# Transformer blocks with gated feed-forward, linear attention and causal biased softmax attention

A Trainium2 kernel in raw Bass, and a series of changes to it. Each change is traced through the code, then its result is given.

Each engine has a `Lane`, a list of instructions in program order, and every marked entry adds 1 to that lane's semaphore; an entry waits on the (semaphore, count) pairs in its `after` list. Many buffers in SBUF and the banks in PSUM are `Slot` objects, mostly handed out by `Ring`, and `take()` returns the waits left in `free` by the last user. `attn1` runs 16 units, four sequences of four 128-row query tiles. For each unit, the tensor engine computes scores into PSUM, `add_bias` puts them into `F`, `mlp` adds a Gelu network over the heads and masks, and `window` does the exponents, transposes and value products while scoring the next unit. `project_out` then turns the result in two halves through `TP` slots and adds its product to `x`, with its later steps run from `fill` during the next unit.

## The inputs

The reference program's inputs, by name, type and shape:

~~~text
L0_attn_x: float32 [4, 512, 128]
L0_attn_W_qkv: float32 [128, 3072]
L0_attn_RF: float32 [16, 64, 64]
L0_attn_W_out: float32 [1024, 128]
L0_attn_b_out: float32 [128]
L0_ffn_w_gate: float32 [16, 128]
L0_ffn_w1_e: float32 [16, 64, 128]
L0_ffn_w3_e: float32 [16, 64, 128]
L0_ffn_w2_e: float32 [16, 128, 64]
L0_ffn_w1_s: float32 [128, 128]
L0_ffn_w3_s: float32 [128, 128]
L0_ffn_w2_s: float32 [128, 128]
L1_attn_w_qkv: float32 [128, 3072]
L1_attn_w_o: float32 [1024, 128]
L1_attn_log_p: float32 [16, 1, 1]
L1_attn_log_a: float32 [16, 1, 1]
L1_attn_w1: float32 [32, 32]
L1_attn_b1: float32 [32]
L1_attn_w2: float32 [32, 16]
L1_attn_b2: float32 [16]
L1_ffn_Wg: float32 [128, 512]
L1_ffn_bg: float32 [512]
L1_ffn_Wu: float32 [128, 512]
L1_ffn_bu: float32 [512]
L1_ffn_Wd: float32 [512, 128]
L1_ffn_bd: float32 [128]
L1_ffn_Wq: float32 [128, 512]
L1_ffn_keys: float32 [4, 64, 2, 64]
L1_ffn_down_embed: float32 [512, 128]
L1_ffn_up_embed: float32 [512, 128]
~~~

## The kernel

This version passes the check below. Parts that the changes do not touch are left out, as marked.

~~~python
from contextlib import ExitStack
from concourse import bass, mybir
F32 = mybir.dt.float32
F16 = mybir.dt.float16
BF16 = mybir.dt.bfloat16
ALU = mybir.AluOpType
ACT = mybir.ActivationFunctionType
AX_X = mybir.AxisListType.X
class Lane:
    def __init__(self, sem):
        self.sem = sem
        self.items = []
        self.n = 0
    def add(self, fn, after=(), mark=True):
        self.items.append((fn, tuple(after), mark))
        if mark:
            self.n += 1
        return (self.sem, self.n)
    def issue(self, eng):
        seen = {}
        for fn, after, mark in self.items:
            for sem, value in after:
                if seen.get(sem.name, 0) < value:
                    eng.wait_ge(sem, value)
                    seen[sem.name] = value
            ins = fn(eng)
            if mark:
                ins.then_inc(self.sem, 1)
class Slot:
    def __init__(self, ap):
        self.ap = ap
        self.free = []
    def take(self):
        waits, self.free = self.free, []
        return waits
class Ring:
    def __init__(self, slots):
        self.slots = slots
        self.i = 0
    def next(self):
        s = self.slots[self.i % len(self.slots)]
        self.i += 1
        return s
def build(nc, t, out):
    with ExitStack() as ctx:
        def sb(name, shape, dt=F32):
            return ctx.enter_context(nc.sbuf_tensor(name, shape, dt))
        def sem(name):
            return ctx.enter_context(nc.semaphore(name))
        pe, act, dve, pool, sp = (Lane(sem(n)) for n in ("s_pe", "s_act", "s_dve", "s_pool", "s_sp"))
        PS = [Slot(ctx.enter_context(nc.psum_tensor(f"ps{i}", [128, 512], F32))) for i in range(8)]
# ... lines 52 to 57 left out
        tri = sb("tri", [128, 4, 4])
        small = sb("small", [128, 1024])
        park = sb("park", [128, 4096])
        def half(a, n):
            return park[:, a:a + n // 2].bitcast(F16)
# ... lines 63 to 66 left out
        parked = nc.dram_tensor("parked", (128, 3072), F32, kind="Internal").ap()
# ... lines 68 to 84 left out
        def r0(n, dt=F32):
            nonlocal o
            w = n if dt == F32 else n // 2
            v = reg0[:, o:o + w]
            o += w
            return v if dt == F32 else v.bitcast(dt)
        w13_h, w13_l = r0(2304, F16), r0(2304, F16)
        w2 = r0(1152).rearrange("p (b n) -> p b n", b=9)
# ... lines 93 to 100 left out
        NW = 24608
        work = sb("work", [128, NW])
        def wk(a, n, dt=F32):
            assert a + n <= NW
            v = work[:, a:a + n]
            return v if dt == F32 else v.bitcast(dt)
        ctb = wk(23000, 1024, BF16)[0:48, :]
        def mm(o_, l, r, start, stop, after=(), mark=False):
            return pe.add(lambda e: e.matmul(o_, l, r, start=start, stop=stop), after, mark)
        def tp(o_, i_, ident, after=(), mark=False):
            return pe.add(lambda e: e.transpose(o_, i_, ident), after, mark)
        def af(o_, i_, f, after=(), **kw):
            return act.add(lambda e: e.activation(o_, i_, f, **kw), after)
        def tt(lane, o_, a, b, op, after=()):
            return lane.add(lambda e: e.tensor_tensor(o_, a, b, op), after)
        def ts(lane, o_, a, s1, s2, op0, op1=None, after=()):
            if op1 is None:
                return lane.add(lambda e: e.tensor_scalar(o_, a, s1, None, op0), after)
            return lane.add(lambda e: e.tensor_scalar(o_, a, s1, s2, op0, op1), after)
        def stt(o_, a, s, b, op0, op1, after=(), **kw):
            return dve.add(lambda e: e.scalar_tensor_tensor(out=o_, in0=a, scalar=s, in1=b, op0=op0, op1=op1, **kw),
                           after)
        def cp(lane, o_, i_, after=()):
            return lane.add(lambda e: e.tensor_copy(o_, i_), after)
        def red(o_, i_, op, after=()):
            return dve.add(lambda e: e.tensor_reduce(o_, i_, AX_X, op), after)
        def ms(lane, o_, v, after=()):
            return lane.add(lambda e: e.memset(o_, v), after)
        loads = {}
        def load(key, dst, src, after=(), lane=sp):
            if key not in loads:
                loads[key] = [sem(f"l_{key}"), 0]
            s = loads[key]
            s[1] += 16
            sm = s[0]
            lane.add(lambda e: e.dma_start(dst, src).then_inc(sm, 16), after, False)
        def got(key):
            return (loads[key][0], loads[key][1])
# ... lines 139 to 185 left out
        def split(hi, lo, src, after, lane):
            a = af(hi, src, ACT.Copy, after)
            return tt(lane, lo, src, hi, ALU.subtract, [a, *after])
# ... lines 189 to 193 left out
        def fold(dst_h, dst_l, lefts, rights, n, after, ring):
# ... lines 195 to 206 left out
            return done[-1]
        mv = small[:, 0:32].rearrange("p (t s) -> p t s", s=2)
        rs = small[:, 32:96].rearrange("p (k t) -> p k t", t=16)
        bst = small[:, 96:192].rearrange("p (t s) -> p t s", s=6)
        XH = [Slot(park[:, 3072 + 512 * i:3584 + 512 * i].rearrange("p (t d) -> p t d", t=4)) for i in range(2)]
        xh_ring = Ring(XH)
        xt_free = []
        EPS = 1e-5
        def layernorm(x_ready, banks):
            nonlocal xt_free
            xt_wait, xt_free = xt_free, []
            done = []
            ring = Ring(banks)
            for c in range(4):
                r = slice(4 * c, 4 * c + 4)
# ... lines 222 to 249 left out
        def proj_t(o_, wh, wl, c, after, mark=True):
            s_ = slice(512 * c, 512 * c + 512)
            mm(o_, wh, xth[:, s_], True, False, after)
            mm(o_, wh, xtl[:, s_], False, False)
            return mm(o_, wl, xth[:, s_], False, True, mark=mark)
        def proj_n(o_, wh, wl, i, after, mark=True):
            s_ = slice(128 * i, 128 * i + 128)
            mm(o_, xth[:, s_], wh, True, False, after)
            mm(o_, xth[:, s_], wl, False, False)
            return mm(o_, xtl[:, s_], wh, False, True, mark=mark)
        spl = small[:, 192:576].bitcast(BF16).rearrange("p (t k e) -> p t k e", t=16, k=3)
        rem = small[:, 576:832].rearrange("p (t e) -> p t e", t=16)
        ct_free = []
        def spread(src, tiles, after, bk):
# ... lines 264 to 269 left out
            done = []
            for q in range(len(tiles) // 4):
                w = bk.take()
                v = bk.ap[0:48, 0:256].bitcast(BF16)
# ... lines 274 to 283 left out
        def ffn0(x_ready):
            nonlocal ct_free, xt_free
            H = [Slot(wk(4608 * i, 4608).rearrange("p (b n) -> p b n", b=9)) for i in range(2)]
            SG = Ring([Slot(wk(9216 + 512 * i, 512)) for i in range(3)])
            HU = Ring([Slot(wk(10752 + 512 * i, 512)) for i in range(3)])
            xt = layernorm(x_ready, [PS[7], PS[6]])
            G = wk(12288, 1600)
            S = G[:, 0:256].rearrange("p (t e) -> p t e", t=16)
# ... lines 292 to 339 left out
            ct = spread(q2f, list(range(16)), [a], PS[7])
            gr, ur, cr = Ring([PS[0], PS[1]]), Ring([PS[2], PS[3]]), Ring([PS[4], PS[5]])
            x_done = []
            def up(c):
# ... lines 344 to 346 left out
                for b_ in range(9):
# ... lines 348 to 355 left out
                    if b_ == 8:
                        f = tt(dve, hs.ap[:, b_, :], sg.ap, u_.ap[:, :], ALU.mult, [z, mu, *hw, *work_free])
                        sg.free = [f]
                        u_.free = [f]
                    else:
                        k_ = cr.next()
                        mc = mm(k_.ap[:, :], sel[:, b_, :], ctb[:, 512 * c:512 * c + 512], True, True,
                                [ct[c], k_sel, *k_.take()], True)
                        hu = HU.next()
                        y = tt(dve, hu.ap, sg.ap, u_.ap[:, :], ALU.mult, [z, mu, *hu.take(), *work_free])
                        sg.free = [y]
                        u_.free = [y]
                        f = tt(dve, hs.ap[:, b_, :], hu.ap, k_.ap[:, :], ALU.mult, [y, mc, *hw])
                        hu.free = [f]
                        k_.free = [f]
                    done.append(f)
                return done[-1]
            def down(c, h_done):
                bk = PS[6]
                w = bk.take()
                for j in range(4):
                    for b_ in range(9):
                        m = mm(bk.ap[:, 128 * j:128 * j + 128], H[c % 2].ap[:, b_, 128 * j:128 * j + 128], w2[:, b_, :],
                               b_ == 0, b_ == 8, [h_done, got("w2"), *w], j == 3 and b_ == 8)
                H[c % 2].free = [m]
                xv = x[:, 4 * c:4 * c + 4, :].rearrange("p t d -> p (t d)")
# ... lines 382 to 394 left out
        def attn0(x_ready):
            nonlocal ct_free, xt_free
            PK = wk(0, 4096).rearrange("p (t n) -> p t n", t=4)
            VV = wk(4096, 4096).rearrange("p (t n) -> p t n", t=4)
            PQ = wk(8192, 4096).rearrange("p (b n) -> p b n", b=8)
            KVT = wk(12288, 1024).rearrange("p (b n) -> p b n", b=8)
            KW = wk(13312, 1024).rearrange("p (b n) -> p b n", b=8)
            KS = wk(14336, 16).rearrange("p (b n) -> p b n", b=8)
            NR = wk(14352, 64).rearrange("p (t e) -> p t e", t=4)
# ... lines 404 to 406 left out
            x_done = []
            ring = Ring([PS[0], PS[1], PS[2], PS[3]])
            kw_free, kv_free, pk_free, pq_free, nr_free, ks_free = [], [z1], [], [], [], [z1]
            for c in range(4):
# ... lines 411 to 424 left out
                for p in range(8):
# ... lines 426 to 428 left out
                    if p % 2:
                        a = af(PQ[:, p, :], bk.ap[:, :], ACT.Relu, [m, *pq_free, *work_free])
                    else:
                        a = ts(dve, PQ[:, p, :], bk.ap[:, :], 0.0, None, ALU.max, after=[m, *pq_free, *work_free])
                    bk.free = [a]
# ... lines 434 to 436 left out
                for p in range(8):
                    for j in range(4):
                        m = mm(kb.ap[:, p:p + 1], PK[:, j, 128 * p:128 * p + 128], ones[:, 0:1], j == 0, j == 3,
                               [*ev, k_ones, *w], p == 7 and j == 3)
                a = cp(dve, KS[0:64, :, 0], kb.ap[0:64, 0:8], [m, *ks_free])
                ks = cp(dve, KS[64:128, :, 1], kb.ap[64:128, 0:8], [m, *ks_free])
                kb.free = [ks]
                kd = []
                for q in range(2):
                    bk = PS[6 + q]
                    w = bk.take()
                    for u in range(4):
                        p = 4 * q + u
                        for j in range(4):
                            m = mm(bk.ap[:, 128 * u:128 * u + 128], VV[:, j, 128 * p:128 * p + 128],
                                   PK[:, j, 128 * p:128 * p + 128], j == 0, j == 3, [*ev, *evp, *w], u == 3 and j == 3)
                    bv = bk.ap[:, :].rearrange("p (b n) -> p b n", b=4)
                    a = cp(dve, KVT[0:64, 4 * q:4 * q + 4, 0:64], bv[0:64, :, 0:64], [m, *kv_free])
# ... lines 455 to 460 left out
                for j in range(4):
                    for p in range(8):
                        m = mm(nb.ap[:, 16 * j + 2 * p:16 * j + 2 * p + 2], PQ[:, p, 128 * j:128 * j + 128], KS[:, p, :],
                               True, True, [pq[6], pq[7], ks, *w], j == 3 and p == 7)
                ks_free = [m]
                NRf = NR.rearrange("p t e -> p (t e)")
# ... lines 467 to 493 left out
                for j in range(4):
                    o_ = bk.ap[:, 128 * j:128 * j + 128]
                    mm(o_, ones[0:1, :], rows[0:1, 0:128], True, False, [got("f1"), *w])
                    for p in range(8):
                        m = mm(o_, PQ[:, p, 128 * j:128 * j + 128], KW[:, p, :], False, p == 7, [b, *kw],
                               j == 3 and p == 7)
                pq_free = [m]
                kw_free = [m]
# ... lines 502 to 507 left out
        def ffn1(x_ready):
            nonlocal xt_free
            PT = wk(0, 8192).rearrange("p (b n) -> p b n", b=4)
            HF = [Slot(wk(8192 + 4096 * i, 4096).rearrange("p (b n) -> p b n", b=8)) for i in range(2)]
            SG = Ring([Slot(wk(16384 + 512 * i, 512)) for i in range(2)])
            SM = Ring([Slot(wk(17408 + 512 * i, 512)) for i in range(2)])
            DD = Ring([Slot(wk(18432 + 2048 * i, 2048)) for i in range(1)])
            EE = Ring([Slot(wk(20480 + 512 * i, 512)) for i in range(3)])
            PP = Ring([Slot(wk(22016 + 512 * i, 512)) for i in range(2)])
            TK = Ring([Slot(wk(23040 + 400 * i, 400)) for i in range(2)])
            xt = layernorm(x_ready, [PS[7], PS[6]])
            sr, tr = Ring([PS[0], PS[1]]), Ring([PS[2], PS[3]])
            ptd = []
            pend = []
            def back(i, pp, f):
                bk = tr.next()
                w = bk.take()
                for q in range(4):
                    m = tp(bk.ap[:, 128 * q:128 * q + 128], pp.ap[:, 128 * q:128 * q + 128], idf[:, :], [f, *w], q == 3)
                pp.free = [m]
                a = af(PT[:, :, 128 * i:128 * i + 128], bk.ap[:, :].rearrange("p (b n) -> p b n", b=4), ACT.Copy,
                       [m, *work_free])
                bk.free = [a]
                ptd.append(a)
            for i in range(16):
# ... lines 533 to 563 left out
                b = tt(dve, e8, v8, nm.unsqueeze(2).to_broadcast([128, 4, 8]), ALU.add, [n_])
                z = af(tk.ap[:, 352:384], tk.ap[:, 352:384], ACT.Exp, [b])
                es = []
                for h_ in range(4):
                    ee = EE.next()
                    y = af(ee.ap, dd.ap[:, 512 * h_:512 * h_ + 512], ACT.Exp, [dh[h_], n_, *ee.take(), *work_free],
                           bias=nm[:, h_:h_ + 1])
                    es.append((ee, y))
# ... lines 572 to 580 left out
                    elif h_ < 3:
                        p_ = stt(pp.ap, ee.ap, zz[:, h_:h_ + 1], pp.ap, ALU.mult, ALU.add, [f, p_])
                    else:
                        p_ = stt(pp.ap, ee.ap, zz[:, h_:h_ + 1], pp.ap, ALU.mult, ALU.add, [f, p_], accum_out=acc)
                    ee.free = [p_]
# ... lines 586 to 589 left out
                pend.append((i, pp, f))
                if len(pend) > 1:
                    back(*pend.pop(0))
            back(*pend.pop(0))
            gr, ur = Ring([PS[0], PS[1]]), Ring([PS[4], PS[5]])
            x_done = []
            def up(c):
# ... lines 597 to 622 left out
            def down(c, h_done):
                bk = PS[6]
                w = bk.take()
                for j in range(4):
                    o_ = bk.ap[:, 128 * j:128 * j + 128]
                    mm(o_, ones[0:1, :], rows[0:1, 128:256], True, False, [got("f1"), k_ones, *w])
                    for b_ in range(8):
                        m = mm(o_, HF[c % 2].ap[:, b_, 128 * j:128 * j + 128], wdue[:, b_, :], False, b_ == 7,
                               [h_done, k_fold1], j == 3 and b_ == 7)
                HF[c % 2].free = [m]
                xv = x[:, 4 * c:4 * c + 4, :].rearrange("p t d -> p (t d)")
# ... lines 634 to 645 left out
        def tables1(w):
            w = [*w, got("a1"), got("dst")]
            kt, dn, w1d, w1k = (scr[:, a:b] for a, b in ((0, 640), (640, 1152), (1152, 1280), (1280, 1408)))
            z = af(pa[:, 0:2], pa[:, 0:2], ACT.Exp, w)
            z = af(pab[:, :, :], pab[:, :, :], ACT.Exp, w)
            z = af(pa[:, 0:2], pa[:, 0:2], ACT.Ln, [z], bias=1.0)
            z = af(pab[:, :, :], pab[:, :, :], ACT.Ln, [z], bias=1.0)
# ... lines 653 to 676 left out
            return [*done, k2]
        def attn1(x_ready):
            nonlocal xt_free
            FA = wk(0, 8192)
            QH, QL, KH, KL = (wk(8192 + 2048 * i, 2048, F16).rearrange("p (b n) -> p b n", b=8) for i in range(4))
            vx = scr[:, :].bitcast(F16).rearrange("p (i s h d) -> p i s h d", i=2, s=2, h=16)
            VX = [(vx[:, i, 0], vx[:, i, 1]) for i in range(2)]
            VX += [tuple(wk(16384 + 1040 * i + 520 * j, 520, F16).rearrange("p (h d) -> p h d", h=16)
                         for j in range(2)) for i in range(2)]
            TB = Ring([Slot(wk(18464 + 256 * i, 256, F16)) for i in range(4)])
            HL = Ring([Slot(v.rearrange("p (g s n) -> p g s n", g=8, s=2))
                       for v in (wk(19488, 512, F16), wk(20000, 512, F16), half(3072, 1024), half(3584, 1024))])
            GB = Ring([Slot(wk(20512 + 512 * i, 512)) for i in range(4)])
            PB = Ring([Slot(park[:, 512 * i:512 * i + 512]) for i in range(4)])
            TP = Ring([Slot(v) for v in (wk(22560, 512, F16), half(2048, 1024), half(2560, 1024))])
            mxc = wk(23072, 256).rearrange("p (h q) -> p h q", h=16)
            OO = wk(23584, 1024)
            dummy = small[:, 864:865]
            z0 = [ms(dve, dummy, 0.0)]
            mx = small[:, 832:848]
            rd = small[:, 848:864]
            xt = layernorm(x_ready, [PS[7], PS[6]])
            for v in VX:
                ms(dve, v[0][:, :, 64:65], 1.0, work_free)
                v1 = ms(dve, v[1][:, :, 64:65], 0.0, work_free)
            qk_ring = Ring([PS[0], PS[1]])
            tr = Ring([PS[2], PS[3]])
            gr = Ring([PS[4], PS[5]])
            pv_ring = Ring([PS[6], PS[7], PS[5]])
            sc_ring = Ring([PS[4], PS[0], PS[1]])
            wf = [*work_free, *tabs]
            for b_ in PB.slots + HL.slots + TP.slots + GB.slots:
                b_.free = [*xt, *x_ready[3], *wf]
            ident = idf[:, :]
            st = {"qt": [], "vx": [], "oo": [], "mx": [], "mc": [], "v": None, "q": {}, "f": [[]] * 16}
            x_done = [[] for _ in range(4)]
            def project_qk(c, b0, b1, turning, on):
                def step(p, off, hi, lo, b0, b1, lane):
                    n = off + 128 * p
                    m0 = proj_t(b0.ap[:, :], wa_h[:, n:n + 128], wa_l[:, n:n + 128], c, [xt[c], *k_wa, *b0.take()])
                    n += 1024
                    m1 = proj_t(b1.ap[:, :], wa_h[:, n:n + 128], wa_l[:, n:n + 128], c, b1.take())
                    ra, rb = turning.next(), turning.next()
                    a = tt(dve, ra.ap, b0.ap[:, :], cs[:, 0, :], ALU.mult, [m0, got("a1"), *ra.take()])
                    b = tt(dve, rb.ap, b1.ap[:, :], cs[:, 1, :], ALU.mult, [m1, *rb.take()])
                    b0.free = [a]
                    b1.free = [b]
                    q_ = tt(pool, ra.ap, ra.ap, rb.ap, ALU.add, [a, b])
                    rb.free = [q_]
                    h = af(hi[:, p, :], ra.ap, ACT.Copy, [q_, *st["qt"], *wf])
                    l = tt(lane, lo[:, p, :], ra.ap, hi[:, p, :], ALU.subtract, [h, q_, *st["qt"], *wf])
                    ra.free = [l]
                    st["q"][lane.sem.name] = l
                i = 0
                for p in range(8):
                    for off, hi, lo in ((0, QH, QL), (2048, KH, KL)):
                        r = (p, off, hi, lo, b0.next(), b1.next(), on[i % len(on)])
                        i += 1
                        yield lambda r=r: step(*r)
            def project_v(c):
                pr = Ring([PS[0], PS[1]])
                for j in range(4):
                    for n in range(2):
                        bk = pr.next()
                        s_ = slice(4096 + 512 * n, 4096 + 512 * n + 512)
                        m = proj_n(bk.ap[:, :], wa_h[:, s_], wa_l[:, s_], 4 * c + j, bk.take())
                        hi, lo = (v[:, 8 * n:8 * n + 8, 0:64] for v in VX[j])
                        v = bk.ap[:, :].rearrange("p (h d) -> p h d", h=8)
                        h = af(hi, v, ACT.Copy, [m, *st["vx"], *wf])
                        v_ = tt(dve, lo, v, hi, ALU.subtract, [h, m, *st["vx"], *wf])
                        bk.free = [v_]
                st["v"] = v_
            class Unit:
                pass
            def score(u, h):
                J, i0 = u.J, u.i0
                bk = sc_ring.next()
                r = slice(64 * (h % 2), 64 * (h % 2) + 64)
                qh, ql, kh, kl = QH[r, h // 2, i0:i0 + 128], QL[r, h // 2, i0:i0 + 128], KH[r, h // 2, 0:J], \
                    KL[r, h // 2, 0:J]
                mm(bk.ap[:, 0:J], ql, kh, True, False, [*st["q"].values(), *bk.take()])
                mm(bk.ap[:, 0:J], qh, kh, False, False)
                m = mm(bk.ap[:, 0:J], qh, kl, False, True, mark=True)
                u.scores.append((h, bk, m))
                st["qt"] = [m]
            def add_bias(u):
                J = u.J
                h, bk, m = u.scores.pop(0)
                u.s0 = stt(u.F[:, 0:J // 4, h, :], bk.ap[:, 0:J].rearrange("p (a b) -> p a b", b=4), 0.125,
                           kn[:, h, 512 - J:512].rearrange("p (a b) -> p a b", b=4), ALU.mult, ALU.add,
                           [m, *st["f"][h], *wf])
                bk.free = [u.s0]
            def cut(u, q, lane=pool):
                hl = HL.next()
                w = hl.take()
                v = u.FL[:, 512 * q:512 * q + 512].rearrange("p (g n) -> p g n", g=8)
                a = af(hl.ap[:, :, 0, :], v, ACT.Copy, [u.s0, *w])
                b = tt(lane, hl.ap[:, :, 1, :], v, hl.ap[:, :, 0, :], ALU.subtract, [a, u.s0, *w])
                return hl, b
            def turn(hl, b, k):
                tb, bk = TB.next(), tr.next()
                v = bk.ap[:, 0:256].bitcast(F16)
                w = bk.take()
                for g in range(4):
                    n = 128 * (3 - g)
# ... lines 782 to 788 left out
            def sliding(tab, n):
                v = tab[:, n:n + 128]
                return bass.AP(v.tensor, v.offset, [[640, 128], [4, 4], [1, 128]])
            def hidden_mix(u, h, m):
                def out_(g):
                    bk, w, k, gb, z = m
                    n, f = 256 * k + 64 * g, 128 * (3 - g)
                    return mm(bk.ap[:, n:n + 64], gb.ap[:, f:f + 128], w2b[:, :], True, True, [z, *w], g == 3)
                m_ = hb = None
                if h:
                    q, k, tb, ready = h
                    bk = gr.next()
                    o4 = bk.ap[:, :].rearrange("p (g n) -> p g n", g=4)
                    n = 128 + u.i0 - 32 * q - 16 * k - 12
                    w = [*bk.take(), *tabs, k_idh]
                for g in range(4):
                    if h:
                        if g < 2:
                            mm(o4, idh[:, :], sliding((ct_h, ct_l)[g], n), g == 0, False, w)
                        else:
                            e = mm(bk.ap[:, :], (ws_h, ws_l)[g - 2][:, :], tb.ap, False, g == 3, [ready], g == 3)
                    if m:
                        m_ = out_(g)
                if m:
                    m[3].free = [m_]
                if h:
                    tb.free = [e]
                    gb = GB.next()
                    z = af(gb.ap, bk.ap[:, :], ACT.Gelu, [e, *gb.take()], bias=b1c[:, 0:1])
                    bk.free = [z]
                    hb = (gb, z)
                return hb, m_
            def mlp(u, nxt, fill):
                nq = 4 * (u.it + 1)
                order = list(range(nq - 4, nq)) + list(range(nq - 4))
                steps = [(q, k) for q in order for k in range(2)]
                cuts = [cut(u, q, lane) for q, lane in zip(order[:2], (dve, pool))]
                af(small[:, 865:866], dummy, ACT.Gelu, z0)
                ta, hb, late, u.marks = [], [], [], []
                for n in range(len(steps) + 3):
                    if n < len(steps):
                        q, k = steps[n]
                        if k == 0 and n // 2 + 2 < len(order):
                            cuts.append(cut(u, order[n // 2 + 2]))
                        ta.append(turn(*cuts[n // 2], k))
                    h = m = None
                    if 1 <= n <= len(steps):
                        h = (*steps[n - 1], *ta[n - 1])
                    if n >= 3:
                        q, k = steps[n - 3]
                        if k == 0:
                            wb = qk_ring.next()
                            ww = wb.take()
                        m = (wb, ww, k, *hb[n - 3])
                    r, m_ = hidden_mix(u, h, m)
                    if 1 <= n and len(fill) > 1:
                        fill.pop(0)()
                    if r:
                        hb.append(r)
                    if n >= 3 and k == 1:
                        fv = u.FL[:, 512 * q:512 * q + 512]
                        f_ = tt(dve, fv, fv, wb.ap[:, :], ALU.add, [m_, cuts[(n - 3) // 2][1]])
                        wb.free = [f_]
                        v = fv.rearrange("p (a h b) -> p a h b", h=16, b=4)
                        if q >= nq - 4:
                            d = 32 * q - u.i0
                            f_ = pool.add(lambda e, v=v, d=d: e.affine_select(
                                out=v, in_=v, compare_op=ALU.is_ge, fill=-3.0e38, base=-d,
                                pattern=[[-4, 8], [0, 16], [-1, 4]], channel_multiplier=1), [f_])
                            u.marks.append(f_)
                        late.append((q, v, f_))
                        while len(late) > (2 if q >= nq - 4 else 1):
                            peak(late.pop(0), u)
                af(small[:, 865:866], dummy, ACT.Exp, z0)
                for r in late:
                    peak(r, u)
                u.marks.append(f_)
            def peak(r, u):
                q, v, f = r
                u.mc = dve.add(lambda e: e.tensor_reduce(mxc[:, :, q], v.rearrange("p a h b -> p h a b"),
                                                         mybir.AxisListType.XY, ALU.max), [f, *st["mc"]])
            def window(u, nxt, fill):
                J, it, c = u.J, u.it, u.c
                nq = 4 * (it + 1)
                b = red(mx, mxc[:, :, 0:nq], ALU.max, [u.mc, *st["mx"]])
                st["mc"] = [b]
                b = ts(dve, mx, mx, -1.0, None, ALU.mult, after=[b])
                if nxt:
                    score(nxt, 0)
                while fill:
                    fill.pop(0)()
                ex, tps = [], []
                for k_ in range(-1, 18):
                    k = k_ + 1
                    if k < 16:
                        pb = PB.next()
                        e_ = af(pb.ap[:, 0:J].rearrange("p (a b) -> p a b", b=4), u.F[:, 0:J // 4, k, :], ACT.Exp,
                                [b, *u.marks, *pb.take()], bias=mx[:, k:k + 1])
                        ex.append((pb, e_))
                        st["f"][k] = [e_]
                    k = k_
                    if 1 <= k <= 16:
                        pb, e_ = ex[k - 1]
                        bk, tb = tr.next(), TP.next()
                        w = bk.take()
                        for jt in range(it + 1):
                            m = tp(bk.ap[:, 128 * jt:128 * jt + 128], pb.ap[:, 128 * jt:128 * jt + 128], ident,
                                   [e_, *w], jt == it)
                        pb.free = [m]
                        tps.append((tb, halves(bk, tb, J, m)))
                    if nxt and 1 <= k <= 16:
                        if k < 16:
                            score(nxt, k)
                        add_bias(nxt)
                    if k == 17:
                        out_steps = project_out(u)
                        out_steps.pop(0)()
                    if 2 <= k <= 17:
                        h = k - 2
                        tb, a = tps[h]
                        if h % 4 == 0:
                            pvb = pv_ring.next()
                            w = pvb.take()
                        o_ = pvb.ap[:, 65 * (h % 4):65 * (h % 4) + 65]
                        for jt in range(it + 1):
                            n = 128 * jt
                            vh, vl = VX[jt][0][:, h, :], VX[jt][1][:, h, :]
                            mm(o_, tb.ap[:, 512 + n:640 + n], vh, jt == 0, False, [a, st["v"], v1, *w])
                            mm(o_, tb.ap[:, n:n + 128], vh, False, False)
                            m = mm(o_, tb.ap[:, n:n + 128], vl, False, jt == it, mark=jt == it)
                        tb.free = [m]
                        if h % 4 == 3:
                            v = pvb.ap[:, 0:260].rearrange("p (h d) -> p h d", h=4)
                            r_ = rd[:, h - 3:h + 1]
                            a = dve.add(lambda e, v=v, r_=r_: e.reciprocal(r_, v[:, :, 64]), [m])
                            o2 = OO[:, 64 * (h - 3):64 * h + 64].rearrange("p (h d) -> p h d", h=4)
                            u.b = tt(dve, o2, v[:, :, 0:64], r_.unsqueeze(2).to_broadcast([128, 4, 64]),
                                     ALU.mult, [a, *st["oo"], *wf])
                            pvb.free = [u.b]
                st["mx"] = [ex[-1][1]]
                st["vx"] = [m]
                return out_steps
            def halves(bk, tb, J, m):
                h = af(tb.ap[:, 0:J], bk.ap[:, 0:J], ACT.Copy, [m, *tb.take()])
                l = tt(dve, tb.ap[:, 512:512 + J], bk.ap[:, 0:J], tb.ap[:, 0:J], ALU.subtract, [h, m])
                bk.free = [l]
                return l
            def project_out(u):
                c, it = u.c, u.it
                tbs = []
                def turned(q):
                    b = u.b
                    bk, tb = tr.next(), TP.next()
                    w = bk.take()
                    for i in range(4):
                        n = 512 * q + 128 * i
                        m = tp(bk.ap[:, 128 * i:128 * i + 128], OO[:, n:n + 128], ident, [b, *w], i == 3)
                    tbs.append((tb, halves(bk, tb, 512, m)))
                    st["oo"] = [m]
                def product():
                    bk = PS[7]
                    w = bk.take()
                    o_ = bk.ap[:, 0:128]
                    for q in range(2):
                        tb, a = tbs[q]
                        for i in range(4):
                            n, r = 128 * i, slice(512 * q + 128 * i, 512 * q + 128 * i + 128)
                            mm(o_, tb.ap[:, 512 + n:640 + n], wo_h[:, r], q == 0 and i == 0, False, [a, *k_wa, *w])
                            mm(o_, tb.ap[:, n:n + 128], wo_h[:, r], False, False)
                            m = mm(o_, tb.ap[:, n:n + 128], wo_l[:, r], False, q == 1 and i == 3, mark=i == 3)
                        tb.free = [m]
                    xv = x[:, 4 * c + it, :]
                    f = tt(dve, xv, o_, xv, ALU.add, [m])
                    bk.free = [f]
                    x_done[c].append(f)
                    u.end = [m, f]
                return [lambda: turned(0), lambda: turned(1), product]
            def unit(c, it):
                u = Unit()
                u.c, u.it, u.i0, u.J = c, it, 128 * it, 128 * (it + 1)
                u.scores = []
                u.FL = FA[:, 0:16 * u.J]
                u.F = u.FL.rearrange("p (a h b) -> p a h b", h=16, b=4)
                return u
            units = [unit(c, it) for c in range(4) for it in range(4)]
            for f in project_qk(0, Ring([PS[0], PS[1]]), Ring([PS[4], PS[5]]), Ring(PB.slots + GB.slots), [dve, pool]):
                f()
            for h in range(16):
                score(units[0], h)
                add_bias(units[0])
            project_v(0)
            fill = []
            for u, nxt in zip(units, [*units[1:], None]):
                if u.it == 3 and u.c < 3:
                    for f in project_qk(u.c + 1, Ring([PS[6]]), Ring([PS[7]]), PB, [pool]):
                        fill[-1:-1] = [f, lambda: None]
                mlp(u, nxt, fill)
                fill = window(u, nxt, fill)
                if nxt and nxt.it == 0:
                    project_v(nxt.c)
            for f in fill:
                f()
            prev = u
            m_v = st["v"]
            xt_free = [m_v]
            return x_done, prev.end
        work_free, reg0_free = [], []
        k_rf = got("a0")
        fr = Ring([PS[1], PS[2]])
        fold(wq_h, wq_l, [s_qk[:, p, :] for p in range(8)], [s_rf[:, p, :] for p in range(8)], 2, [k_rf], fr)
        k_fold0 = fold(wkr_h, wkr_l, [s_qk[:, 8 + p, :] for p in range(8)], [s_rf[:, p, :] for p in range(8)], 2,
                       [k_rf], fr)
        k_fold1 = fold(wk_h, wk_l, [s_wqT[:, p, :] for p in range(4)], [s_key[:, p, :] for p in range(4)], 1,
                       [got("f1")], fr)
        xr, free = ffn0([[got(f"x{c}")] for c in range(4)])
        k_wa = []
        stage = Ring([Slot(wk(16400 + 1024 * i, 1024)) for i in range(6)])
        for i in range(5):
            s_ = stage.next()
            load(f"wa{i}", s_.ap, t["wa"][:, 1024 * i:1024 * i + 1024], [k_fold1, k_fold0, k_de, k_gu, k_wv])
            k_wa.append(split(wa_h[:, 1024 * i:1024 * i + 1024], wa_l[:, 1024 * i:1024 * i + 1024], s_.ap,
                              [got(f"wa{i}")], pool))
        s_ = stage.next()
        load("wo", s_.ap, t["wo"], [k_fold1, k_fold0, k_de, k_gu, k_wv])
        k_wa.append(split(wo_h[:, :], wo_l[:, :], s_.ap, [got("wo")], pool))
        work_free = free
# ... lines 1015 to 1038 left out
        def _(e):
            sp.issue(e)
        @block.tensor
        def _(e):
            pe.issue(e)
        @block.scalar
        def _(e):
            act.issue(e)
        @block.vector
        def _(e):
            dve.issue(e)
        @block.gpsimd
        def _(e):
            pool.issue(e)
def _layout(i):
# ... lines 1054 to 1062 left out
    def pairs(a):
        b = np.zeros((a.shape[0] // 2, 128, 128), f4)
        b[:, :64, :64] = a[0::2]
        b[:, 64:, 64:] = a[1::2]
        return b.transpose(1, 0, 2)
# ... lines 1068 to 1080 left out
    def turned(a):
        return a.reshape(128, 16, 2, 32)[:, :, ::-1].reshape(128, 1024)
# ... lines 1083 to 1085 left out
    def spaced(a):
        b = np.zeros((a.shape[0], 4, a.shape[1], 4), f4)
        for j in range(4):
            b[:, j, :, j] = a
        return b.reshape(a.shape[0] * 4, a.shape[1] * 4)
# ... lines 1091 to 1096 left out
    t["b2b"] = np.tile(g["L1_attn_b2"][None], (128, 1))
    lp, la = g["L1_attn_log_p"].reshape(16), g["L1_attn_log_a"].reshape(16)
    t["lp_c"] = np.tile(np.repeat(lp, 4), 2)[:, None]
    t["la_c"] = np.tile(np.repeat(la, 4), 2)[:, None]
    t["pab"] = np.tile(np.stack([lp, la])[None], (128, 1, 1))
# ... lines 1102 to 1105 left out
    t["c_tri"] = np.tile((q[None, :] < q[:, None]).astype(f4)[None], (128, 1, 1))
# ... lines 1107 to 1110 left out
    t["c_rope"] = np.stack([np.tile(np.cos(emb).astype(f4).T, (2, 1)),
                            np.tile((np.sin(emb).astype(f4) * sign).T, (2, 1))], axis=1)
# ... lines 1113 to 1116 left out
def kernel(**inputs):
# ... lines 1118 to 1123 left out
    for name, a in _layout(inputs).items():
        arrays[f"in_{name}_dram"] = a
        t[name] = nc.dram_tensor(f"in_{name}_dram", a.shape, _mybir.dt.from_np(a.dtype), kind="ExternalInput").ap()
    o = nc.dram_tensor("out_0_dram", (4, 512, 128), _mybir.dt.float32, kind="ExternalOutput").ap()
# ... lines 1128 to 1131 left out
~~~

## The check

Each version is built for the chip and then run in the instruction-level simulator with its race detector on. The run must end, and the outputs must be finite and agree with the reference within bounds. A version can fail by a data race (a PSUM bank conflict among them), a semaphore race, a deadlock, NaN or inf, wrong values, a read of memory that it has not written, or a refusal by the build. The simulator fills memory that was never written with NaN and refuses most reads of bytes that still belong to an earlier tile.

## Change 1, to the kernel above

~~~diff
--- before.py
+++ after.py
@@ -702,8 +702,7 @@
             qk_ring = Ring([PS[0], PS[1]])
             tr = Ring([PS[2], PS[3]])
             gr = Ring([PS[4], PS[5]])
-            pv_ring = Ring([PS[6], PS[7], PS[5]])
-            sc_ring = Ring([PS[4], PS[0], PS[1]])
+            pv_ring = Ring([PS[6], PS[7], PS[4], PS[5]])
             wf = [*work_free, *tabs]
             for b_ in PB.slots + HL.slots + TP.slots + GB.slots:
                 b_.free = [*xt, *x_ready[3], *wf]
@@ -750,7 +749,7 @@
                 pass
             def score(u, h):
                 J, i0 = u.J, u.i0
-                bk = sc_ring.next()
+                bk = qk_ring.next()
                 r = slice(64 * (h % 2), 64 * (h % 2) + 64)
                 qh, ql, kh, kl = QH[r, h // 2, i0:i0 + 128], QL[r, h // 2, i0:i0 + 128], KH[r, h // 2, 0:J], \
                     KL[r, h // 2, 0:J]
@@ -823,7 +822,7 @@
                 order = list(range(nq - 4, nq)) + list(range(nq - 4))
                 steps = [(q, k) for q in order for k in range(2)]
                 cuts = [cut(u, q, lane) for q, lane in zip(order[:2], (dve, pool))]
-                af(small[:, 865:866], dummy, ACT.Gelu, z0)
+                af(dummy, dummy, ACT.Gelu, z0)
                 ta, hb, late, u.marks = [], [], [], []
                 for n in range(len(steps) + 3):
                     if n < len(steps):
@@ -857,9 +856,13 @@
                                 pattern=[[-4, 8], [0, 16], [-1, 4]], channel_multiplier=1), [f_])
                             u.marks.append(f_)
                         late.append((q, v, f_))
-                        while len(late) > (2 if q >= nq - 4 else 1):
+                        if len(late) > 2 and q < nq - 4 or len(late) > 4:
                             peak(late.pop(0), u)
-                af(small[:, 865:866], dummy, ACT.Exp, z0)
+                af(dummy, dummy, ACT.Exp, z0)
+                if nxt:
+                    score(nxt, 0)
+                while fill:
+                    fill.pop(0)()
                 for r in late:
                     peak(r, u)
                 u.marks.append(f_)
@@ -867,26 +870,20 @@
                 q, v, f = r
                 u.mc = dve.add(lambda e: e.tensor_reduce(mxc[:, :, q], v.rearrange("p a h b -> p h a b"),
                                                          mybir.AxisListType.XY, ALU.max), [f, *st["mc"]])
-            def window(u, nxt, fill):
+            def window(u, nxt):
                 J, it, c = u.J, u.it, u.c
                 nq = 4 * (it + 1)
                 b = red(mx, mxc[:, :, 0:nq], ALU.max, [u.mc, *st["mx"]])
                 st["mc"] = [b]
                 b = ts(dve, mx, mx, -1.0, None, ALU.mult, after=[b])
-                if nxt:
-                    score(nxt, 0)
-                while fill:
-                    fill.pop(0)()
                 ex, tps = [], []
-                for k_ in range(-1, 18):
-                    k = k_ + 1
+                for k in range(20):
                     if k < 16:
                         pb = PB.next()
                         e_ = af(pb.ap[:, 0:J].rearrange("p (a b) -> p a b", b=4), u.F[:, 0:J // 4, k, :], ACT.Exp,
                                 [b, *u.marks, *pb.take()], bias=mx[:, k:k + 1])
                         ex.append((pb, e_))
                         st["f"][k] = [e_]
-                    k = k_
                     if 1 <= k <= 16:
                         pb, e_ = ex[k - 1]
                         bk, tb = tr.next(), TP.next()
@@ -900,7 +897,7 @@
                         if k < 16:
                             score(nxt, k)
                         add_bias(nxt)
-                    if k == 17:
+                    if k == 14:
                         out_steps = project_out(u)
                         out_steps.pop(0)()
                     if 2 <= k <= 17:
@@ -983,7 +980,7 @@
                     for f in project_qk(u.c + 1, Ring([PS[6]]), Ring([PS[7]]), PB, [pool]):
                         fill[-1:-1] = [f, lambda: None]
                 mlp(u, nxt, fill)
-                fill = window(u, nxt, fill)
+                fill = window(u, nxt)
                 if nxt and nxt.it == 0:
                     project_v(nxt.c)
             for f in fill:
~~~

The change moves `score` onto `qk_ring`, gives `pv_ring` four banks, makes the dummy activations write `dummy`, drains `fill` at the end of `mlp`, and calls `project_out` at `k == 14`. Two things are to be checked: whether the `TP` slot filled by `turned(0)` stays untouched until `product` reads it, and whether `dummy` stays finite and ordered across all units.

`TP` has three slots and a unit takes 18. With `k == 14`, heads 0 to 13 take indices 0 to 13, `turned(0)` takes 14, heads 14 and 15 take 15 and 16, and `turned(1)` takes 17. Indices 14 and 17 are both slot 2, and only `product` refills its `free`. The second half therefore overwrites the first, a fault that gives finite wrong sums in `x`.

`dummy` is set to 0 once, by `z0`, and each `mlp` now applies Gelu and then Exp to it in place. The order is sound: `gr` has two banks, so the third `z` waits for a matmul group that waited for the first `z`, which counts later on `s_act` than the dummy Gelu. In `window` the fifth exponent waits, through its `PB` slot, for a transpose that waited for the first exponent, so the Exp is ordered before the next unit's Gelu as well.

The value is not sound. Exp leaves 1, then about 2.32, 9.93 and 20,600 after four units. In the fifth, Gelu keeps 20,600 and its Exp lies far beyond fp32, whose limit is an argument near 88.7. `dummy` becomes infinite in the fifth of 16 units, before any output can be compared.

Verdict: it produces NaN or inf.

Result: the version produced NaN or inf.

~~~text
NonfiniteError: dt.float32@small_set+864:[[1024, 128], [1, 1]]_acted has 128 nonfinite elements, 100%
~~~

## Change 2, to the kernel above

~~~diff
--- before.py
+++ after.py
@@ -702,8 +702,7 @@
             qk_ring = Ring([PS[0], PS[1]])
             tr = Ring([PS[2], PS[3]])
             gr = Ring([PS[4], PS[5]])
-            pv_ring = Ring([PS[6], PS[7], PS[5]])
-            sc_ring = Ring([PS[4], PS[0], PS[1]])
+            pv_ring = Ring([PS[6], PS[7], PS[4], PS[5]])
             wf = [*work_free, *tabs]
             for b_ in PB.slots + HL.slots + TP.slots + GB.slots:
                 b_.free = [*xt, *x_ready[3], *wf]
@@ -750,7 +749,7 @@
                 pass
             def score(u, h):
                 J, i0 = u.J, u.i0
-                bk = sc_ring.next()
+                bk = qk_ring.next()
                 r = slice(64 * (h % 2), 64 * (h % 2) + 64)
                 qh, ql, kh, kl = QH[r, h // 2, i0:i0 + 128], QL[r, h // 2, i0:i0 + 128], KH[r, h // 2, 0:J], \
                     KL[r, h // 2, 0:J]
@@ -857,9 +856,13 @@
                                 pattern=[[-4, 8], [0, 16], [-1, 4]], channel_multiplier=1), [f_])
                             u.marks.append(f_)
                         late.append((q, v, f_))
-                        while len(late) > (2 if q >= nq - 4 else 1):
+                        if len(late) > 2 and q < nq - 4 or len(late) > 4:
                             peak(late.pop(0), u)
                 af(small[:, 865:866], dummy, ACT.Exp, z0)
+                if nxt:
+                    score(nxt, 0)
+                while fill:
+                    fill.pop(0)()
                 for r in late:
                     peak(r, u)
                 u.marks.append(f_)
@@ -867,26 +870,20 @@
                 q, v, f = r
                 u.mc = dve.add(lambda e: e.tensor_reduce(mxc[:, :, q], v.rearrange("p a h b -> p h a b"),
                                                          mybir.AxisListType.XY, ALU.max), [f, *st["mc"]])
-            def window(u, nxt, fill):
+            def window(u, nxt):
                 J, it, c = u.J, u.it, u.c
                 nq = 4 * (it + 1)
                 b = red(mx, mxc[:, :, 0:nq], ALU.max, [u.mc, *st["mx"]])
                 st["mc"] = [b]
                 b = ts(dve, mx, mx, -1.0, None, ALU.mult, after=[b])
-                if nxt:
-                    score(nxt, 0)
-                while fill:
-                    fill.pop(0)()
                 ex, tps = [], []
-                for k_ in range(-1, 18):
-                    k = k_ + 1
+                for k in range(20):
                     if k < 16:
                         pb = PB.next()
                         e_ = af(pb.ap[:, 0:J].rearrange("p (a b) -> p a b", b=4), u.F[:, 0:J // 4, k, :], ACT.Exp,
                                 [b, *u.marks, *pb.take()], bias=mx[:, k:k + 1])
                         ex.append((pb, e_))
                         st["f"][k] = [e_]
-                    k = k_
                     if 1 <= k <= 16:
                         pb, e_ = ex[k - 1]
                         bk, tb = tr.next(), TP.next()
@@ -900,7 +897,7 @@
                         if k < 16:
                             score(nxt, k)
                         add_bias(nxt)
-                    if k == 17:
+                    if k == 14:
                         out_steps = project_out(u)
                         out_steps.pop(0)()
                     if 2 <= k <= 17:
@@ -983,7 +980,7 @@
                     for f in project_qk(u.c + 1, Ring([PS[6]]), Ring([PS[7]]), PB, [pool]):
                         fill[-1:-1] = [f, lambda: None]
                 mlp(u, nxt, fill)
-                fill = window(u, nxt, fill)
+                fill = window(u, nxt)
                 if nxt and nxt.it == 0:
                     project_v(nxt.c)
             for f in fill:
~~~

The change moves `score` onto `qk_ring`, gives `pv_ring` four banks, delays the `peak` calls, drains `fill` at the end of `mlp`, and calls `project_out` at `k == 14`. Two things are to be checked: whether each `qk_ring` bank is read by `add_bias` before its next use, and whether `turned(0)` and `turned(1)` hold distinct `TP` slots until `product`.

In `mlp` each `wb` taken at `k == 0` is released by `wb.free = [f_]` at `k == 1`, so both `qk_ring` banks are released before `score(nxt, 0)`. From then on, iteration `k` scores head k and `add_bias` pops head k-1. The bank of head k last held head k-2, released by `bk.free = [u.s0]` one iteration earlier. This place holds.

A unit takes 18 of the three `TP` slots. At `k == 14`, `turned(0)` takes index 14, heads 14 and 15 take 15 and 16, and `turned(1)` takes 17. Indices 14 and 17 are both `half(2560, 1024)` in `park`. `turned(0)` emptied that `free` list, so `turned(1)` takes no wait from it.

After the last unit, `for f in fill:` issues `turned(1)` and `product` back to back. The ACT copy into `tb.ap[:, 0:J]` waits only for `turned(1)`'s own transposes. The `q == 0` matmuls reading that slot wait for `turned(0)`'s subtraction, `k_wa` and `PS[7]`. Neither waits for the other, so ACT overwrites `park` while the tensor engine reads it.

Verdict: it fails with a data race.

Result: the version failed with a data race.

~~~text
RaceCondition: Single-core race (core 0)
WRITE(park) without proper synchronization with prior op READ(park) which is PE instruction #10450, but this WRITE is only synchronized with PE instructions through #10447.
Prior Instruction I-12511 :  PE Matmult out=[dt.float32@ps7_set:[[512, 128], [1, 128]]] in=[dt.float16@wo_l_set:[[1024, 128], [1, 128]], dt.float16@park_set+5120:[[8192, 128], [1, 128]]] start_tensor_calc=False stop_tensor_calc=False tile_size=(128, 128) tile_position=(0, 0) 
Current Instruction I-15799 : ACT Activation wait:S[s_pe]>=2448 out=[dt.float16@park_set+5120:[[8192, 128], [1, 512]]] in=[dt.float32@ps3_set:[[512, 128], [1, 512]], 0, 1, 0] func=ActivationFunctionType.Copy  update:S[s_act]++1
~~~

## Change 3, to the kernel above

~~~diff
--- before.py
+++ after.py
@@ -886,7 +886,6 @@
                                 [b, *u.marks, *pb.take()], bias=mx[:, k:k + 1])
                         ex.append((pb, e_))
                         st["f"][k] = [e_]
-                    k = k_
                     if 1 <= k <= 16:
                         pb, e_ = ex[k - 1]
                         bk, tb = tr.next(), TP.next()
~~~

The change deletes `k = k_` in `window`, so the whole loop body uses the index `k_ + 1`. Two things are to be checked: whether all 16 heads still pass through exponent, transpose and value product with `ex`, `tps` and `out_steps` filled before use, and whether `add_bias(nxt)` overwrites a head of `F` only after the exponent that reads it.

`for k_ in range(-1, 18)` with `k = k_ + 1` gives `k` from 0 to 18. Exponents run at 0 to 15 and append to `ex`; the transpose at `k` in 1 to 16 reads `ex[k - 1]`, appended one iteration before. `tps` gains head k-1 there, and the product at `k` in 2 to 17 reads `tps[k - 2]`. `k == 17` is reached, so `out_steps` is set, and `turned(0)` reads heads 0 to 7 of `OO` behind a `u.b` set at head 11. All 16 heads pass, and `k` = 18 does nothing.

In `F`, column `64 * a + 4 * h + b` belongs to head `h` whatever `J` is, so the next unit's head `h` overlaps only this unit's head `h`. At iteration `k`, `add_bias(nxt)` writes head k-1 and waits on `*st["f"][h]`, set at iteration k-1 to the exponent reading that head.

The shorter lead also keeps `PB` sound: exponent k+4 reuses the slot of exponent k, whose `pb.free = [m]` was set at iteration k+1.

Verdict: it passes the check.

Result: the version passed the check.

## Change 4, to the kernel above

~~~diff
--- before.py
+++ after.py
@@ -857,9 +857,13 @@
                                 pattern=[[-4, 8], [0, 16], [-1, 4]], channel_multiplier=1), [f_])
                             u.marks.append(f_)
                         late.append((q, v, f_))
-                        while len(late) > (2 if q >= nq - 4 else 1):
+                        if len(late) > 2 and q < nq - 4 or len(late) > 4:
                             peak(late.pop(0), u)
-                af(small[:, 865:866], dummy, ACT.Exp, z0)
+                af(dummy, dummy, ACT.Exp, z0)
+                if nxt:
+                    score(nxt, 0)
+                while fill:
+                    fill.pop(0)()
                 for r in late:
                     peak(r, u)
                 u.marks.append(f_)
~~~

The change delays the `peak` calls, makes the dummy `Exp` write `dummy` in place, and adds `score(nxt, 0)` and the draining of `fill` at the end of `mlp`. Two things are to be checked: whether `dummy` stays finite over repeated units, and whether `add_bias` consumes exactly one entry of `nxt.scores` for each of the 16 heads.

After `z0`, only the Exp writes `dummy`, and each unit reads the result of the last: 0 becomes 1, then about 2.72, 15.2 and 3.8 million, and the fifth unit overflows fp32. That is a fault, but it needs five units.

The end of `mlp` now calls `score(nxt, 0)`, and `window` still calls it too. `nxt.scores` then holds heads 0, 0, 1, ..., 15, which is 17 entries, while `add_bias(nxt)` runs 16 times. In the first unit's `window`, with `J` = 256 for `nxt`, the pop at `k` = 1 writes head 0 of `F` in `work`, and the pop at `k` = 2 writes the same columns.

The second write waits on its own score and on `st["f"][0]`. That exponent waited for `b`, the negated maximum, issued on DVE before the first `add_bias`. That score and that exponent were both issued before the first `add_bias`, so neither waited for the first `u.s0`, and two DVE writes of `work` stand unordered, four units before the overflow. Both carry the same scores, so that pair alone changes no value, but head 15 of `nxt` is never written.

Verdict: it fails with a data race.

Result: the version failed with a data race.

~~~text
RaceCondition: Single-core race (core 0)
WRITE(work) without proper synchronization with prior op WRITE(work) which is DVE instruction #1319, but this WRITE is only synchronized with DVE instructions through #1317.
Prior Instruction I-18667 : DVE TensorScalarPtr out=[dt.float32@work_set:[[24608, 128], [64, 64], [1, 4]]] in=[dt.float32@ps0_set:[[512, 128], [1, 256]], 0.125, dt.float32@reg0_set+256:[[8192, 128], [1, 256]]] op0=AluOpType.mult reverse0=False op1=AluOpType.add reverse1=False apply_transpose=False is_tensor_scalar_addr=False is_scalar_tensor_tensor=True is_tensor_tensor_scan=False negate_second_output=False  update:S[s_dve]++1
[cut]
~~~

## Change 5, to the kernel above

~~~diff
--- before.py
+++ after.py
@@ -823,7 +823,7 @@
                 order = list(range(nq - 4, nq)) + list(range(nq - 4))
                 steps = [(q, k) for q in order for k in range(2)]
                 cuts = [cut(u, q, lane) for q, lane in zip(order[:2], (dve, pool))]
-                af(small[:, 865:866], dummy, ACT.Gelu, z0)
+                af(dummy, dummy, ACT.Gelu, z0)
                 ta, hb, late, u.marks = [], [], [], []
                 for n in range(len(steps) + 3):
                     if n < len(steps):
~~~

The change makes the dummy `Gelu` activation at the start of `mlp` write `dummy` instead of `small[:, 865:866]`. Two things are to be checked: whether every later read of `dummy` is ordered after that write although the activations wait only on `z0`, and whether the value held in `dummy` stays finite through all units.

Every `af` adds 1 to `s_act`, and the Trainium skill's page "PSUM — Partial Sum Buffer" states that the ScalarE queue is strict FIFO. The dummy Gelu is issued before the first `z` in `hidden_mix`. `gr` has two banks and `bk.free = [z]`, so the third matmul group waits for the first `z`, and the third `z` waits for that group's `e`. Even the shortest `mlp` has eight steps and so eight `z`. ACT has thus waited past the Gelu's count before the dummy Exp reads `dummy`.

From that Exp to the next unit's Gelu, `window` issues 16 exponents over four `PB` slots. The fifth waits on `pb.free = [m]`, a transpose that waited for the first exponent, which counts later than the dummy Exp. Read and write, and successive writes, are ordered.

For the value, `z0` sets 0 and the first Gelu waits on it. Gelu of 0 is 0, and the Exp still writes `small[:, 865:866]`, so nothing else enters `dummy`. All 16 units keep 0 there.

Verdict: it passes the check.

Result: the version passed the check.

## Change 6, to the kernel above

~~~diff
--- before.py
+++ after.py
@@ -750,7 +750,7 @@
                 pass
             def score(u, h):
                 J, i0 = u.J, u.i0
-                bk = sc_ring.next()
+                bk = qk_ring.next()
                 r = slice(64 * (h % 2), 64 * (h % 2) + 64)
                 qh, ql, kh, kl = QH[r, h // 2, i0:i0 + 128], QL[r, h // 2, i0:i0 + 128], KH[r, h // 2, 0:J], \
                     KL[r, h // 2, 0:J]
~~~

The change makes `score` take its bank from the two-bank `qk_ring` instead of the three-bank `sc_ring`. Two things are to be checked: whether `add_bias` has read a bank and set its `free` list before `score` takes that bank again, and whether `mlp` and `project_v` use `PS[0]` and `PS[1]` only when no score is pending there.

At the start, each `score(units[0], h)` is followed at once by `add_bias(units[0])`, which ends with `bk.free = [u.s0]`. In `window`, `score(nxt, 0)` comes first; then iteration `k` from 1 to 15 scores head k and pops head k-1, and `k` = 16 pops head 15. At most two scores are pending, in two banks. Head k takes the bank of head k-2, which `add_bias` read at iteration k-1, so `bk.take()` returns that `u.s0`. Heads k and k-2 also use the same 64 rows.

In `mlp`, `wb` is taken at `k == 0` and released by `wb.free = [f_]` at `k == 1`, and all 16 heads of that unit were popped in the `window` before or, for the first unit, by the opening pairs. `project_v(0)` follows the 16 opening pairs and `project_v(nxt.c)` follows `window`. Its `pr` ring wraps the same `PS[0]` and `PS[1]` slots, so `free` lists carry over. While a score is pending, `tr` uses `PS[2]` and `PS[3]`, value products use `PS[5]` to `PS[7]`, and `product` uses `PS[7]`.

Verdict: it passes the check.

Result: the version passed the check.

## Change 7, on top of change 6

~~~diff
--- before.py
+++ after.py
@@ -702,8 +702,7 @@
             qk_ring = Ring([PS[0], PS[1]])
             tr = Ring([PS[2], PS[3]])
             gr = Ring([PS[4], PS[5]])
-            pv_ring = Ring([PS[6], PS[7], PS[5]])
-            sc_ring = Ring([PS[4], PS[0], PS[1]])
+            pv_ring = Ring([PS[6], PS[7], PS[4], PS[5]])
             wf = [*work_free, *tabs]
             for b_ in PB.slots + HL.slots + TP.slots + GB.slots:
                 b_.free = [*xt, *x_ready[3], *wf]
@@ -857,9 +856,13 @@
                                 pattern=[[-4, 8], [0, 16], [-1, 4]], channel_multiplier=1), [f_])
                             u.marks.append(f_)
                         late.append((q, v, f_))
-                        while len(late) > (2 if q >= nq - 4 else 1):
+                        if len(late) > 2 and q < nq - 4 or len(late) > 4:
                             peak(late.pop(0), u)
                 af(small[:, 865:866], dummy, ACT.Exp, z0)
+                if nxt:
+                    score(nxt, 0)
+                while fill:
+                    fill.pop(0)()
                 for r in late:
                     peak(r, u)
                 u.marks.append(f_)
@@ -867,7 +870,7 @@
                 q, v, f = r
                 u.mc = dve.add(lambda e: e.tensor_reduce(mxc[:, :, q], v.rearrange("p a h b -> p h a b"),
                                                          mybir.AxisListType.XY, ALU.max), [f, *st["mc"]])
-            def window(u, nxt, fill):
+            def window(u, nxt):
                 J, it, c = u.J, u.it, u.c
                 nq = 4 * (it + 1)
                 b = red(mx, mxc[:, :, 0:nq], ALU.max, [u.mc, *st["mx"]])
@@ -886,7 +889,6 @@
                                 [b, *u.marks, *pb.take()], bias=mx[:, k:k + 1])
                         ex.append((pb, e_))
                         st["f"][k] = [e_]
-                    k = k_
                     if 1 <= k <= 16:
                         pb, e_ = ex[k - 1]
                         bk, tb = tr.next(), TP.next()
@@ -983,7 +985,7 @@
                     for f in project_qk(u.c + 1, Ring([PS[6]]), Ring([PS[7]]), PB, [pool]):
                         fill[-1:-1] = [f, lambda: None]
                 mlp(u, nxt, fill)
-                fill = window(u, nxt, fill)
+                fill = window(u, nxt)
                 if nxt and nxt.it == 0:
                     project_v(nxt.c)
             for f in fill:
~~~

The change gives `pv_ring` four banks, delays the `peak` calls, adds `score(nxt, 0)` and the draining of `fill` to `mlp`, drops `window`'s `fill` parameter and deletes `k = k_`. Two things are to be checked: whether the name `fill` inside `window` resolves to the intended list, and whether each head of `nxt` is scored once, into a `qk_ring` bank with no unread score.

`window` never assigns `fill`, so the name resolves to the variable of `attn1`. That is the list passed to `mlp`, which pops it in place until empty. The loop `while fill:` in `window` therefore does nothing, and this place is harmless.

`mlp` now ends with `score(nxt, 0)`, and `window` still opens with it. In `qk_ring`, the first unit's 16 scores and four `wb` use indices 0 to 19. The two scores of head 0 take index 20, `PS[0]`, and 21, `PS[1]`. At `k` = 1, `score(nxt, 1)` takes index 22, `PS[0]` again, before the first `add_bias(nxt)`. That slot's `free` was emptied at index 20, so no wait protects the unread score.

Head 0 uses rows 0 to 63 and head 1 rows 64 to 127. The Trainium skill's page "PSUM — Partial Sum Buffer" states that TensorE writes from different row tiles into one bank and quadrant must be kept apart by software. Here they collide in `PS[0]`. The 17 entries popped 16 times, leaving head 15 unwritten, are a second fault that shows only later.

Verdict: it fails with a data race.

Result: the version failed with a data race.

~~~text
PsumBankConflict: PSUM bank conflict (core 0): PE WRITE(ps0) and the earlier PE WRITE(ps0) both use PSUM bank 0, partitions 0-31, and nothing orders them: the earlier instruction is PE instruction #2578 and engine PE is only synchronized with PE instructions through #2575. PSUM collision: two Tensor Engine matmuls from different row tiles (stationary operands at SBUF partitions 0 and 64, tiling mode 64x128) write the same PSUM bank quadrant (partitions 0-127 and 0-127) without ordering. The PE array runs different row tiles of one tiling mode concurrently; on trn2 this is NRT error 1004 (PSUM_COLLISION) at 4 or more fp32 columns per matmul and silently wrong sums at 1-2 columns. Order the two with a semaphore wait, or put them on different banks. (neuron-cc's scheduler fences such pairs, in a pass concourse does not run; Tile serializes the accesses to each PSUM bank.)
[cut]
~~~
